# A change to a kernel

A Trainium2 kernel in Tile for eight cores. Each change is traced through the code before it is run; then its result is given, and at the end why.

## The inputs

From the reference program:

~~~python
kernel_name = 'mk_macaron_d1_jaxref_r8_c119d0'
~~~

The reference program's inputs, by name, type and shape, before any split over the cores:

~~~text
L0_attn_hidden_states: bfloat16 [4, 512, 256]
L0_attn_wq_a: bfloat16 [256, 64]
L0_attn_q_a_norm_w: bfloat16 [64]
L0_attn_wq_b: bfloat16 [64, 2048]
L0_attn_wkv_a: bfloat16 [256, 128]
L0_attn_kv_a_norm_w: bfloat16 [64]
L0_attn_wkv_b: bfloat16 [64, 2048]
L0_attn_wo: bfloat16 [1024, 256]
L0_ffn_gate_kernel: bfloat16 [256, 8]
L0_ffn_w0_kernel: bfloat16 [8, 256, 512]
L0_ffn_w1_kernel: bfloat16 [8, 256, 512]
L0_ffn_wo_kernel: bfloat16 [8, 512, 256]
~~~

## The kernel

This version passes the check below. Parts that the changes do not touch are left out, as marked.

~~~python
import contextlib
import functools
import math
import ml_dtypes
import numpy as np
import concourse.bass as bass
from concourse import mybir
from concourse.libnrt import (
    PhysicalAddress,
    get_dma_mask_from_physical,
    logical_to_physical_core_id,
)
P = 128
BF = mybir.dt.bfloat16
F32 = mybir.dt.float32
I32 = mybir.dt.int32
ACT = mybir.ActivationFunctionType
ALU = mybir.AluOpType
NE, EMB, MLP, NH, T = 8, 256, 512, 16, 256
NP = NH // 2
SCALE = 128 ** -0.5
KVW = 512 + 130
CAP = 64
ALL = [list(range(8))]
def input_shard_spec():
    return {"L0_attn_hidden_states": (("core_a", "core_b"), "hbm", None)}
def _rope_tables():
    dim, seq, base, factor, orig = 64, 512, 10000.0, 40.0, 512
    def mscale(scale, m):
        return 1.0 if scale <= 1 else 0.1 * m * math.log(scale) + 1.0
    ex = np.arange(0, dim, 2, dtype=np.float64) / dim
    extra = 1.0 / base**ex
    inter = 1.0 / (factor * base**ex)
    def corr(n):
        return dim * math.log(orig / (n * 2 * math.pi)) / (2 * math.log(base))
# ... lines 36 to 47 left out
def _phys(logical, node):
    return logical_to_physical_core_id(logical, node, trn_type="TRN2")
def kernel(tc, ins, outs):
    nc = tc.nc
    V, S, G, PE, SP = nc.vector, nc.scalar, nc.gpsimd, nc.tensor, nc.sync
    ET = mybir.EngineType
# ... lines 54 to 79 left out
    ):
        peer = ap_.tile([P, KVW], BF, name="peer")
        gat = ap_.tile([P, 8, 2, EMB], BF, name="gat")
        dwarm = wp.tile([P, 512], BF, name="dwarm")
# ... lines 84 to 89 left out
        x_sb = ap_.tile([P, 2, EMB], BF, name="x_sb")
        cst = wp.tile([P, 320], BF, name="cst")
        idb, tri, iota = cst[:, 0:128], cst[:, 128:256], cst[:, 256:320]
        SP.dma_start(out=x_sb[:, 0, :], in_=x_in[0, 0:P])
        wg16 = wp.tile([P, 2, NE], BF, name="wg16")
        S.dma_start(out=x_sb[:, 1, :], in_=x_in[0, P:T])
        S.dma_start(out=cst[:], in_=cst_d[:, :])
        wgf = wp.tile([P, 2, 2, NE], F32, name="wgf")
        ones = wp.tile([P, P], BF, name="ones")
        idf = wp.tile([P, P], F32, name="idf")
        G.memset(ones[:], 1.0)
        w0 = [wp.tile([P, 2, MLP], BF, name=f"w0_{e}") for e in range(NE)]
        w1 = [wp.tile([P, 2, MLP], BF, name=f"w1_{e}") for e in range(NE)]
        wo = [wp.tile([P, 4, EMB], BF, name=f"wo_{e}") for e in range(NE)]
        def load_expert(e):
            SP.dma_start(out=w0[e][:], in_=ins["L0_ffn_w0_kernel"][e].rearrange("(k p) m -> p k m", p=P))
            SP.dma_start(out=w1[e][:], in_=ins["L0_ffn_w1_kernel"][e].rearrange("(k p) m -> p k m", p=P))
            SP.dma_start(out=wo[e][:], in_=ins["L0_ffn_wo_kernel"][e].rearrange("(k p) m -> p k m", p=P))
        wqn = wp.tile([64, NH, 64], BF, name="wqn")
        wqp = wp.tile([64, NH, 64], BF, name="wqp")
        wkn = wp.tile([64, NH, 64], BF, name="wkn")
        wvn = wp.tile([64, NH, 64], BF, name="wvn")
        wao = wp.tile([P, NP, EMB], BF, name="wao")
        wa = wp.tile([P, 2, 256], BF, name="wa")
        nw = wp.tile([P, 2], BF, name="nw")
        ktab = wp.tile([P, 2, 2, 64], F32, name="ktab")
        qtab = wp.tile([P, 2, T], F32, name="qtab")
        SP.dma_start(out=wg16[:], in_=ins["L0_ffn_gate_kernel"].rearrange("(k p) e -> p k e", p=P))
        load_expert(0)
        load_expert(1)
        half = SP.partition_id() % 2
        for e in range(2, NE):
            load_expert(e)
        SP.dma_start(out=nw[0:64, 0:1], in_=ins["L0_attn_q_a_norm_w"][:].unsqueeze(1))
        SP.dma_start(out=nw[0:64, 1:2], in_=ins["L0_attn_kv_a_norm_w"][:].unsqueeze(1))
        SP.dma_start(out=nw[64:128, 1:2], in_=ins["L0_attn_kv_a_norm_w"][:].unsqueeze(1))
        wqb = ins["L0_attn_wq_b"].rearrange("r (h d) -> r h d", h=NH)
        wkvb = ins["L0_attn_wkv_b"].rearrange("r (h d) -> r h d", h=NH)
        SP.dma_start(out=wa[:, :, 0:64], in_=ins["L0_attn_wq_a"].rearrange("(k p) n -> p k n", p=P))
        SP.dma_start(out=wa[:, :, 64:192], in_=ins["L0_attn_wkv_a"].rearrange("(k p) n -> p k n", p=P))
        SP.dma_start(out=wqn[:], in_=wqb[:, :, 0:64])
        SP.dma_start(out=wkn[:], in_=wkvb[:, :, 0:64])
        SP.dma_start(out=wvn[:], in_=wkvb[:, :, 64:128])
        SP.dma_start(out=wqp[:], in_=wqb[:, :, 64:128])
        SP.dma_start(out=ktab[:], in_=ktab_d[bass.ds(half, 1)].rearrange("o p t c d -> (o p) t c d"))
        SP.dma_start(out=qtab[:], in_=qtab_d[bass.ds(half, 1)].rearrange("o p c d -> (o p) c d"))
        SP.dma_start(out=wao[:], in_=ins["L0_attn_wo"].rearrange("(q r) n -> r q n", r=P))
        mhalf = wp.tile([P, 2], F32, name="mhalf")
        eps5 = wp.tile([P, 1], F32, name="eps5")
        dum = wp.tile([P, 8], F32, name="dum")
        kc = wp.tile([P, 2], BF, name="kc")
# ... lines 141 to 143 left out
        V.memset(dum[:], 0.0)
        def table(func, dep):
            S.activation(out=dum[0:1, 0:1], in_=dep, func=func)
        def rsqrt_pool(dst, var, eps):
            ve = wk.tile(list(var.shape), F32, name="ve")
            G.tensor_scalar(out=ve[:], in0=var, scalar1=eps, scalar2=None, op0=ALU.add)
            G.tensor_tensor(out=dst, in0=ve[:], in1=mhalf[:, 0:var.shape[1]], op=ALU.pow)
        def rsqrt_act(dst, var, eps):
            ln = wk.tile(list(var.shape), F32, name="lnv")
            S.activation(out=ln[:], in_=var, func=ACT.Ln, bias=eps[:])
            S.activation(out=dst, in_=ln[:], func=ACT.Exp, scale=-0.5)
        def warm(n, cols=512):
            t = ps.tile([P, 512], F32, name="h")
            for _ in range(n):
                PE.matmul(out=t[:, 0:cols], lhsT=dwarm[:, 0:128], rhs=dwarm[:, 0:cols], start=True, stop=True)
        def ln_stats(src):
            st = wk.tile([P, 6], F32, name="bnst")
            mv = wk.tile([P, 2], F32, name="mv")
            V.bn_stats(out=st[:], in_=src)
            V.bn_aggr(out=mv[:], in_=st[:])
            return mv
        fsl = ap_.tile([P, 2, T], BF, name="fsl")
        fit = ap_.tile([P, 4, T], BF, name="fit")
        fs = ap_.tile([P, 32], F32, name="fs")
        class Ffn:
            def __init__(self, src, tag, final):
                self.src, self.tag, self.final = src, tag, final
                self.acc = [src[:, t, :] for t in range(2)]
                def pair(shape, dt, name):
                    return [ap_.tile(shape, dt, name=f"{name}{tag}{t}") for t in range(2)]
                self.xTT = ap_.tile([P, 2, 2, P], BF, name="xT" + tag)
                self.xT = [self.xTT[:, t] for t in range(2)]
                self.gT = pair([P, 2, P], F32, "gT")
                self.xh = pair([P, EMB], BF, "xh")
                self.cw, self.mkb = pair([P, NE], F32, "cw"), pair([P, NE], BF, "mkb")
                self.oh, self.ohw = pair([P, NE, CAP], BF, "oh"), pair([P, NE, CAP], BF, "ohw")
                self.ohwT = pair([P, 4, P], BF, "ohwT")
                self.its, self.h1, self.ys, self.mv = {}, {}, {}, {}
                self.gt, self.xg, self.yp = {}, {}, {}
                self.sx = None
                self.yp[0] = [wk.tile([P, EMB], BF, name=f"yp{t}") for t in range(2)]
                for t in range(2):
                    G.memset(self.yp[0][t][64 * t:64 * t + 64], 0.0)
            def stats(self, t):
                mv = ln_stats(self.src[:, t, :])
                rstd = wk.tile([P, 2], F32, name="rstd")
                rsqrt_pool(rstd[:, 0:1], mv[:, 1:2], 1e-5)
                self.mv[t] = mv, rstd
            def rhalf(self, t):
                rstd = self.mv[t][1]
                G.tensor_scalar(out=rstd[:, 1:2], in0=rstd[:, 0:1], scalar1=-0.5, scalar2=None, op0=ALU.mult)
            def norm(self, t):
                mv, rstd = self.mv[t]
                V.tensor_scalar(out=self.xh[t][:], in0=self.src[:, t, :], scalar1=mv[:, 0:1], scalar2=rstd[:, 0:1],
                                op0=ALU.subtract, op1=ALU.mult)
            def flip(self, t, cp=None):
                pT = pm.tile([P, 2, P], BF, name="m")
                for k in range(2):
                    PE.transpose(out=pT[:, k, :], in_=self.xh[t][:, k * P:(k + 1) * P], identity=idb)
                (cp or V.tensor_copy)(out=self.xT[t], in_=pT[:])
            def gate_t(self, t, cp):
                pT = pm.tile([P, 2, P], self.src.dtype, name="m")
                for k in range(2):
                    PE.transpose(out=pT[:, k, :], in_=self.src[:, t, k * P:(k + 1) * P], identity=idb if self.src.dtype == BF else idf[:])
                cp(out=self.gT[t][:], in_=pT[:])
            def gate_mm(self, t):
                lgp = self.gt[t] = pm.tile([P, NE], F32, name="m")
                for k in range(2):
                    PE.matmul(out=lgp[:], lhsT=self.gT[t][:, k, :], rhs=wgf[:, t, k, :], start=(k == 0), stop=(k == 1))
            def gate_a(self, t):
                m8 = wk.tile([P, 8], F32, name="m8")
                V.max(out=m8[:], in_=self.gt[t][:])
                self.gt[t] = self.gt[t], m8
            def gate_b(self, t):
                lg, m8 = self.gt[t]
                V.tensor_scalar(out=self.mkb[t][:], in0=lg[:], scalar1=m8[:, 1:2], scalar2=0.25, op0=ALU.is_ge, op1=ALU.mult)
                rstd = self.mv[t][1]
                nb = wk.tile([P, 1], F32, name="nb")
                V.tensor_scalar(out=nb[:], in0=m8[:, 0:1], scalar1=m8[:, 1:2], scalar2=rstd[:, 1:2], op0=ALU.add, op1=ALU.mult)
                th = wk.tile([P, NE], F32, name="th")
                S.activation(out=th[:], in_=lg[:], func=ACT.Tanh, bias=nb[:], scale=rstd[:, 0:1])
                self.gt[t] = th
            def gate_p(self, t):
                pos = pm.tile([P, NE], F32, name="m")
                PE.matmul(out=pos[:], lhsT=tri, rhs=self.mkb[t][:], start=True, stop=True)
                self.gt[t] = self.gt[t], pos
            def gate_c(self, t):
                th, pos = self.gt[t]
                pm_ = wk.tile([P, NE], BF, name="posm")
                V.scalar_tensor_tensor(out=pm_[:], in0=self.mkb[t][:], scalar=-128.0, in1=pos[:], op0=ALU.mult, op1=ALU.add)
                self.gt[t] = th, pm_
            def gate_w(self, t):
                V.scalar_tensor_tensor(out=self.cw[t][:], in0=self.gt[t][0][:], scalar=1.0, in1=self.mkb[t][:], op0=ALU.add, op1=ALU.mult)
            def gate_d(self, t):
                V.tensor_tensor(out=self.oh[t][:], in0=iota.unsqueeze(1).to_broadcast([P, NE, CAP]),
                                in1=self.gt[t][1][:].unsqueeze(2).to_broadcast([P, NE, CAP]), op=ALU.is_equal)
            def gate_e(self, t):
                G.tensor_tensor(out=self.ohw[t][:], in0=self.oh[t][:],
                                in1=self.cw[t][:].unsqueeze(2).to_broadcast([P, NE, CAP]), op=ALU.mult)
            def flip_oh(self, t):
                pT = pm.tile([P, 4, P], BF, name="m")
                for p in range(4):
                    PE.transpose(out=pT[:, p, :], in_=self.ohw[t][:, 2 * p:2 * p + 2, :].rearrange("p a b -> p (a b)"), identity=idb)
                V.tensor_copy(out=self.ohwT[t][:], in_=pT[:])
            def _hid(self, key, e, rhs, mid=None):
                for w, wt in enumerate((w0[e], w1[e])):
                    hp = ps.tile([P, 4, P], F32, name="h")
                    for m in range(4):
                        for k in range(2):
                            PE.matmul(out=hp[:, m, :], lhsT=wt[:, k, m * P:(m + 1) * P], rhs=rhs(k),
                                      start=(k == 0), stop=(k == 1))
                    if w == 0:
                        sl = self.sl = wk.tile([P, 4, P], BF, name="sl")
                        S.activation(out=sl[:], in_=hp[:], func=ACT.Silu)
                        if mid is not None:
                            mid()
                self.h1[key] = hp, sl
            def hid(self, e, t, mid=None):
                self._hid((e, t), e, lambda k: self.xT[t][:, k, :], mid)
            def mul(self, *key):
                hp, sl = self.h1.pop(key)
                it = self.its[key] = wk.tile([P, 4, P], BF, name="it")
                V.tensor_tensor(out=it[:], in0=hp[:], in1=sl[:], op=ALU.mult)
            def proj(self, *key):
                it = self.its.pop(key)
                y = self.ys[key] = pm.tile([P, EMB], F32, name="m")
                for m in range(4):
                    PE.matmul(out=y[:], lhsT=it[:, m, :], rhs=wo[key[0]][:, m, :], start=(m == 0), stop=(m == 3))
            def add(self, e, t):
                y = self.ys.pop((e, t))
                dst = wk.tile([P, EMB], F32, name="accs")
                col = e ^ t
                V.scalar_tensor_tensor(out=dst[:], in0=y[:], scalar=self.cw[t][:, col:col + 1], in1=self.acc[t],
                                       op0=ALU.mult, op1=ALU.add)
                self.acc[t] = dst[:]
            def gather(self, p):
                xg = pm.tile([P, 2, 2, P], F32, name="m")
                first = 1 if p == 0 else 0
                for t in range(2):
                    for k in range(2):
                        for i in range(first, 2):
                            off = (i ^ t) * CAP
                            PE.matmul(out=xg[:, i, k, off:off + CAP], lhsT=self.xh[t][:, k * P:(k + 1) * P],
                                      rhs=self.oh[t][:, 2 * p + (i ^ t), :], start=True, stop=True)
                x = self.xg[p] = wk.tile([P, 2, 2, P], BF, name="xgs")
                S.copy(out=x[:, first:2], in_=xg[:, first:2])
            def shid(self, e):
                p, i = e // 2, e % 2
                self._hid((e,), e, lambda k: self.xg[p][:, i, k, :])
            def yout(self, e):
                p, i = e // 2, e % 2
                y = self.ys.pop((e,))
                if i == 0:
                    self.yp[p] = [wk.tile([P, EMB], BF, name=f"yp{t}") for t in range(2)]
                yp = self.yp[p]
                cp = S.copy if e == 7 else V.tensor_copy
                cp(out=yp[1 - i][64:128], in_=y[64:128])
                cp(out=yp[i][0:64], in_=y[0:64])
            def scatter(self, p):
                if p == 0:
                    self.sx = pm.tile([P, 2, EMB], F32, name="m")
                for t in range(2):
                    PE.matmul(out=self.sx[:, t, :], lhsT=self.ohwT[t][:, p, :], rhs=self.yp[p][t][:],
                              start=(p == 0 and t == 0), stop=(p == 3), skip_group_check=True)
            def finish(self, t):
                V.tensor_tensor(out=self.final[:, t, :], in0=self.sx[:, t, :], in1=self.acc[t], op=ALU.add)
            def flag(self, bad=None):
                fl = pm.tile([1, 48], F32, name="m")
                n = 14
                for lo, t, c0, c1 in ((0, 0, 1, 8), (7, 1, 2, 8), (13, 1, 0, 1)):
                    PE.matmul(out=fl[:, lo:lo + c1 - c0], lhsT=kc[:, 0:1], rhs=self.mkb[t][:, c0:c1], start=True, stop=True)
                if bad is not None:
                    n = 46
                    PE.matmul(out=fl[:, 14:46], lhsT=kc[:, 1:2], rhs=bad, start=True, stop=True)
                fi = ap_.tile([1, 1], I32, name="flag" + self.tag)
                V.tensor_reduce(out=fi[:], in_=fl[:, 0:n], axis=mybir.AxisListType.X, op=ALU.max)
                return fi
            def dense(self, experts, clear):
                hp = [[ps.tile([P, 2, T], F32, name="h") for _ in range(2)] for _ in range(2)]
# ... lines 323 to 363 left out
            def sum_sx(self, t):
                dst = wk.tile([P, EMB], F32, name="accs")
                V.tensor_tensor(out=dst[:], in0=self.sx[:, t, :], in1=self.acc[t], op=ALU.add)
                self.acc[t] = dst[:]
            def add_fin(self, e, t):
                col = e ^ t
                V.scalar_tensor_tensor(out=self.final[:, t, :], in0=self.ys.pop((e, t))[:], scalar=self.cw[t][:, col:col + 1],
                                       in1=self.acc[t], op0=ALU.mult, op1=ALU.add)
            def sparse(self, hooks):
                def flow(e):
                    self.shid(e)
                    self.mul(e)
                def down(e):
                    self.proj(e)
                    self.yout(e)
                def hook(k):
                    for fn in hooks.get(k, ()):
                        fn()
                flow(1)
                hook(1)
                self.gather(1)
                flow(2)
                hook(2)
                down(1)
                flow(3)
                hook(3)
                self.gather(2)
                self.scatter(0)
                down(2)
                flow(4)
                hook(4)
                down(3)
                flow(5)
                hook(5)
                self.gather(3)
                self.scatter(1)
                down(4)
                flow(6)
                hook(6)
                down(5)
                flow(7)
                self.scatter(2)
                hook(7)
                down(6)
                down(7)
                hook(8)
                self.scatter(3)
        qsc = wp.tile([64, 1], F32, name="qsc")
        ksc = wp.tile([P, 2], F32, name="ksc")
        vsc = wp.tile([P, 1], F32, name="vsc")
        WB = wp.tile([64, NH, 32, 2], BF, name="WB")
        WkBD = wp.tile([P, NP, 128], BF, name="WkBD")
        WvBD = wp.tile([P, NP, 128], BF, name="WvBD")
        WqT = wp.tile([P, NP, 64], BF, name="WqT")
        WS = wp.tile([64, NP, 128], BF, name="WS")
        Wvo = wp.tile([P, NP, EMB], BF, name="Wvo")
        def prep_pool():
            G.memset(eps5[:], 1e-5)
            G.memset(WkBD[:], 0.0)
            G.memset(WvBD[:], 0.0)
            G.memset(ksc[:], 1.0)
            G.tensor_scalar(out=qsc[:], in0=nw[0:64, 0:1], scalar1=8.0 * SCALE, scalar2=None, op0=ALU.mult)
            G.tensor_scalar(out=vsc[:], in0=nw[:, 1:2], scalar1=8.0, scalar2=None, op0=ALU.mult)
            G.tensor_scalar(out=ksc[64:128, 0:1], in0=nw[64:128, 1:2], scalar1=8.0, scalar2=None, op0=ALU.mult)
            G.tensor_scalar(out=ksc[0:64, 1:2], in0=nw[0:64, 1:2], scalar1=8.0, scalar2=None, op0=ALU.mult)
        def prep_wa():
            raw = wa[:, :, 128:192].rearrange("p k (j o) -> p k j o", o=2)
            rot = wa[:, :, 192:256].rearrange("p k (j o) -> p k j o", o=2)
            G.tensor_scalar(out=rot[:, :, :, 0], in0=raw[:, :, :, 1], scalar1=-1.0, scalar2=None, op0=ALU.mult)
            G.tensor_copy(out=rot[:, :, :, 1], in_=raw[:, :, :, 0])
        def prep_wb():
            qpe = wqp[:].rearrange("r h (j o) -> r h j o", o=2)
            G.tensor_scalar(out=WB[:, :, :, 0], in0=qpe[:, :, :, 1], scalar1=-1.0, scalar2=None, op0=ALU.mult)
            G.tensor_copy(out=WB[:, :, :, 1], in_=qpe[:, :, :, 0])
        def prep_flip(src):
            tq = ps.tile([P, NP, 64], BF, name="h")
            for q in range(NP):
                PE.transpose(out=tq[:, q, :], in_=src[:, 2 * q:2 * q + 2, :].rearrange("r h d -> r (h d)"), identity=idb[0:64, 0:64])
            return tq
        def prep_bd(tq, dst, swap, cps):
            cps[0](out=dst[0:64, :, swap:swap + 64], in_=tq[0:64])
            cps[1](out=dst[64:128, :, 64 - swap:128 - swap], in_=tq[64:128])
        def prep_ws(g):
            mp = ps.tile([64, 4, 128], F32, name="h")
            for q in range(4):
                PE.matmul(out=mp[:, q, :], lhsT=WqT[:, g * 4 + q, :], rhs=WkBD[:, g * 4 + q, :], start=True, stop=True)
            S.copy(out=WS[:, g * 4:g * 4 + 4, :], in_=mp[:])
        def prep_wvo(g, act):
            vp = ps.tile([P, 2, EMB], F32, name="h")
            for q in range(2):
                PE.matmul(out=vp[:, q, :], lhsT=WvBD[:, g * 2 + q, :], rhs=wao[:, g * 2 + q, :], start=True, stop=True)
            if act:
                S.activation(out=Wvo[:, g * 2:g * 2 + 2, :], in_=vp[:], func=ACT.Copy, scale=vsc[:])
            else:
                V.tensor_scalar(out=Wvo[:, g * 2:g * 2 + 2, :], in0=vp[:], scalar1=vsc[:], scalar2=None, op0=ALU.mult)
        table(ACT.Silu, dum[0:1, 1:2])
        x1 = ap_.tile([P, 2, EMB], F32, name="x1")
        f1 = Ffn(x_sb, "a", x1)
# ... lines 462 to 468 left out
        wsum = pm.tile([P, NE], F32, name="m")
# ... lines 470 to 472 left out
        V.scalar_tensor_tensor(out=wgf[:, 0], in0=wsum[:].unsqueeze(1).to_broadcast([P, 2, NE]), scalar=-1.0 / EMB, in1=wg16[:],
                               op0=ALU.mult, op1=ALU.add)
# ... lines 475 to 480 left out
        f1.gate_mm(0)
        f1.flip(1, S.copy)
        f1.gate_mm(1)
        f1.gate_a(0)
        f1.hid(0, 0, mid=lambda: (f1.gate_b(0), f1.gate_p(0)))
        f1.gate_a(1)
        f1.gate_b(1)
        f1.gate_p(1)
        f1.hid(0, 1)
        f1.gate_c(0)
        f1.gate_c(1)
        f1.gate_d(0)
        f1.gate_d(1)
        f1.mul(0, 0)
        f1.gate_w(0)
        f1.gate_w(1)
        f1.gate_e(0)
        f1.gate_e(1)
        G.tensor_copy(out=idf[:], in_=idb)
        f1.gather(0)
        f1.proj(0, 0)
        f1.mul(0, 1)
        f1.proj(0, 1)
        fl1 = f1.flag()
        f1.add(0, 0)
        prep_pool()
        x2T = ap_.tile([P, 2, 2, P], BF, name="x2T")
        mine = ap_.tile([P, KVW], BF, name="mine")
        cm = mine[:, 512:642].rearrange("p (t c) -> p t c", t=2)
        keyT = mine[:, 0:512].rearrange("p (h k) -> p h k", h=2)
        qcp = ap_.tile([P, 2, 64], BF, name="qcp")
        kcat = ap_.tile([P, 2, 192], BF, name="kcat")
        kAB = ap_.tile([P, 2, 2, 64], F32, name="kAB")
        qlT = ap_.tile([64, 2, P], BF, name="qlT")
        ssq = ap_.tile([P, 2, 2], F32, name="ssq")
        rst = ap_.tile([P, 2, 2], F32, name="rst")
        junk = ap_.tile([P, 2, 2, 64], F32, name="junk")
        xc = ap_.tile([P, 2, EMB], BF, name="xc")
        lats, latp, mv2, rs2, st2, epq, lnv = {}, {}, {}, {}, {}, {}, {}
        G.memset(cm[:, :, 64:65], 1.0)
        def lat_aggr(t):
            mv2[t] = mv = wk.tile([P, 2], F32, name="mv")
            V.bn_aggr(out=mv[:], in_=st2[t][:])
            rs2[t] = wk.tile([P, 1], F32, name="rs2")
            rsqrt_pool(rs2[t][:], mv[:, 1:2], 1e-5)
            epq[t] = wk.tile([P, 1], F32, name="epq")
            G.tensor_scalar(out=epq[t][:], in0=mv[:, 1:2], scalar1=1e-5, scalar2=64e-6, op0=ALU.add, op1=ALU.mult)
        def lat_center(t):
            V.tensor_scalar(out=xc[:, t, :], in0=x1[:, t, :], scalar1=mv2[t][:, 0:1], scalar2=None, op0=ALU.subtract)
        def lat_stats(t):
            st2[t] = wk.tile([P, 6], F32, name="bnst")
            V.bn_stats(out=st2[t][:], in_=x1[:, t, :])
        def lat_flip(t):
            pT = pm.tile([P, 2, P], BF, name="m")
            for k in range(2):
                PE.transpose(out=pT[:, k, :], in_=xc[:, t, k * P:(k + 1) * P], identity=idb)
            V.tensor_copy(out=x2T[:, t], in_=pT[:])
        def lat_mm(t):
            lq = lats[t] = pm.tile([P, P], F32, name="m")
            lp = latp[t] = ps.tile([P, 2, 64], F32, name="h")
            for k in range(2):
                PE.matmul(out=lq[:], lhsT=x2T[:, t, k, :], rhs=wa[:, k, 0:128], start=(k == 0), stop=(k == 1))
            for k in range(2):
                PE.matmul(out=lp[:].rearrange("p c d -> p (c d)"), lhsT=x2T[:, t, k, :], rhs=wa[:, k, 128:256], start=(k == 0), stop=(k == 1))
        def lat_sq(t):
            for i in range(2):
                S.activation(out=junk[:, t, i], in_=lats[t][:, i * 64:i * 64 + 64], func=ACT.Square, accum_out=ssq[:, t, i:i + 1])
        def lat_ln(t):
            lnv[t] = wk.tile([P, 2], F32, name="lnv")
            S.activation(out=lnv[t][:], in_=ssq[:, t, :], func=ACT.Ln, bias=epq[t][:])
        def lat_exp(t):
            S.activation(out=rst[:, t, :], in_=lnv[t][:], func=ACT.Exp, scale=-0.5)
        def lat_pe(t):
            V.scalar_tensor_tensor(out=kAB[:, t], in0=latp[t][:], scalar=rs2[t][:], in1=ktab[:, t], op0=ALU.mult, op1=ALU.mult)
        def lat_pa(t):
            V.tensor_tensor(out=kcat[:, t, :].rearrange("p (a d) -> p a d", d=64)[:, 0:3:2, :],
                            in0=kAB[:, t, 0:1, :].to_broadcast([P, 2, 64]), in1=kAB[:, t, 1:2, :].to_broadcast([P, 2, 64]), op=ALU.add)
        def lat_scale_q(t):
            S.activation(out=qcp[:, t, :], in_=lats[t][:, 0:64], func=ACT.Copy, scale=rst[:, t, 0:1])
        def lat_scale_k(t):
            V.tensor_scalar(out=kcat[:, t, 64:128], in0=lats[t][:, 64:128], scalar1=rst[:, t, 1:2], scalar2=None, op0=ALU.mult)
        def lat_cm(t):
            S.copy(out=cm[:, t, 0:64], in_=kcat[:, t, 64:128])
        def lat_k(t, act):
            kT = pm.tile([P, 2, P], BF, name="m")
            PE.transpose(out=kT[:, 0, :], in_=kcat[:, t, 0:128], identity=idb)
            PE.transpose(out=kT[:, 1, :], in_=kcat[:, t, 64:192], identity=idb)
            for h in range(2):
                dst = keyT[:, h, t * P:(t + 1) * P]
                if act:
                    S.activation(out=dst, in_=kT[:, h, :], func=ACT.Copy, scale=ksc[:, h:h + 1])
                else:
                    V.tensor_scalar(out=dst, in0=kT[:, h, :], scalar1=ksc[:, h:h + 1], scalar2=None, op0=ALU.mult)
        def lat_q(t):
            qT = pm.tile([64, P], BF, name="m")
            PE.transpose(out=qT[:], in_=qcp[:, t, :], identity=idb)
            S.activation(out=qlT[:, t, :], in_=qT[:], func=ACT.Copy, scale=qsc[:])
        def guard1():
            rv1 = nc.values_load(fl1[0:1, 0:1], engines=[ET.PE, ET.Activation, ET.DVE])
            for lo, hi in ((1, 5), (5, 8)):
                with tc.If(rv1 > CAP, preferred_fallthrough_block=False):
                    f1.dense(range(lo, hi), hi == 8)
                    S.preload_act_table_set("natural_log_exp_and_others")
        fl = {}
        def flips(**kw):
            for k, w in kw.items():
                fl[k] = prep_flip(w)
        hooks1 = {
            1: [lambda: f1.add(0, 1), lambda: f1.flip_oh(0)],
            2: [lambda: f1.flip_oh(1)],
            7: [lambda: S.preload_act_table_set("natural_log_exp_and_others"), lambda: flips(q=wqn)],
            8: [lambda: flips(k=wkn, v=wvn),
                lambda: S.copy(out=WqT[:], in_=fl["q"][:]),
                lambda: prep_bd(fl["k"], WkBD, 64, (S.copy, S.copy)),
                lambda: prep_bd(fl["v"], WvBD, 0, (S.copy, S.copy))],
        }
        prep_wa()
        prep_wb()
        f1.sparse(hooks1)
        guard1()
        f1.finish(0)
        lat_stats(0)
        f1.finish(1)
        lat_stats(1)
        qt = ap_.tile([P, 2, 2, NP, P], BF, name="qt")
        ex = {}
        ctxT = [ap_.tile([P, NP, P], BF, name=f"ctxT{t}") for t in range(2)]
        rcs = ap_.tile([P, 8, 4], F32, name="rcs")
        rcl = ap_.tile([P, 32], F32, name="rcl")
        bad = ap_.tile([P, 32], BF, name="bad")
        x2 = ap_.tile([P, 2, EMB], F32, name="x2")
        ctxn = {}
        def qprep(u, add_eng, cp_act=False):
            t, g = u // 4, u % 4
            rb = pm.tile([P, 2, 2, P], F32, name="m")
            sp_ = pm.tile([P, 2, P], F32, name="m")
            for p in range(2):
                q = 2 * g + p
                PE.matmul(out=rb[:, p, 0, :], lhsT=wqp[:, 2 * q:2 * q + 2, :].rearrange("r h d -> r (h d)"), rhs=qlT[:, t, :], start=True, stop=True)
                PE.matmul(out=rb[:, p, 1, :], lhsT=WB[:, 2 * q:2 * q + 2].rearrange("r h j o -> r (h j o)"), rhs=qlT[:, t, :], start=True, stop=True)
            for p in range(2):
                PE.matmul(out=sp_[:, p, :], lhsT=WS[:, 2 * g + p, :], rhs=qlT[:, t, :], start=True, stop=True)
            tt = wk.tile([P, 2, 2, P], BF, name="tt")
            V.tensor_tensor(out=tt[:], in0=rb[:], in1=qtab[:, :, t * P:(t + 1) * P].unsqueeze(1).to_broadcast([P, 2, 2, P]), op=ALU.mult)
            gs = slice(2 * g, 2 * g + 2)
            cp = S.copy if cp_act else V.tensor_copy
            cp(out=qt[0:64, t, 1, gs, :], in_=sp_[0:64])
            cp(out=qt[64:128, t, 0, gs, :], in_=sp_[64:128])
            add_eng.tensor_tensor(out=qt[64:128, t, 1, gs, :], in0=tt[64:128, :, 0, :], in1=tt[64:128, :, 1, :], op=ALU.add)
            add_eng.tensor_tensor(out=qt[0:64, t, 0, gs, :], in0=tt[0:64, :, 0, :], in1=tt[0:64, :, 1, :], op=ALU.add)
        def score(u, s, kv):
            t, g = u // 4, u % 4
            x = ex[u, s] = wk.tile([P, 2, 2, 2, P], BF, name=f"ex{s}")
            for kt in range(2):
                sc = ps.tile([P, 2, 2, P], F32, name="h")
                for h in range(2):
                    PE.matmul(out=sc[:, h], lhsT=kv[:, h * T + kt * P:h * T + (kt + 1) * P],
                              rhs=qt[:, t, h, 2 * g:2 * g + 2, :], start=True, stop=True)
                S.activation(out=x[:, kt], in_=sc[:], func=ACT.Exp)
        def ctx(u):
            cx = pm.tile([P, 2, 2, 65], F32, name="m")
            for p in range(2):
                for h in range(2):
                    for j in range(4):
                        kv = (mine, peer)[j // 2]
                        PE.matmul(out=cx[:, p, h, :], lhsT=ex[u, j // 2][:, j % 2, h, p, :],
                                  rhs=kv[:, 512 + (j % 2) * 65:512 + (j % 2) * 65 + 65],
                                  start=(j == 0), stop=(j == 3))
            rc = rcs[:, u, :].rearrange("p (a b c) -> p a b c", a=2, b=2)
            V.reciprocal(out=rc, in_=cx[:, :, :, 64:65])
            cn = ctxn[u] = wk.tile([P, 2, 2, 64], BF, name="ctxn")
            V.tensor_tensor(out=cn[:], in0=cx[:, :, :, 0:64], in1=rc.to_broadcast([P, 2, 2, 64]), op=ALU.mult)
        def flipc(u):
            t, g = u // 4, u % 4
            cT = pm.tile([P, 2, P], BF, name="m")
            for p in range(2):
                PE.transpose(out=cT[:, p, :], in_=ctxn[u][:, p].rearrange("p h d -> p (h d)"), identity=idb)
            V.tensor_copy(out=ctxT[t][:, 2 * g:2 * g + 2, :], in_=cT[:])
        aos = {}
        def wvo(t, g0, g1):
            if g0 == 0:
                aos[t] = pm.tile([P, EMB], F32, name="m")
            for q in range(2 * g0, 2 * g1):
                PE.matmul(out=aos[t][:], lhsT=ctxT[t][:, q, :], rhs=Wvo[:, q, :], start=(q == 0), stop=(q == NP - 1))
            if g1 == 4:
                V.tensor_tensor(out=x2[:, t, :], in0=aos[t][:], in1=x1[:, t, :], op=ALU.add)
        def exact_attention(sc, tp):
            fx = fsl[:].rearrange("p a (b c) -> p (a b) c", c=P)
            fxT = fit[:, 0:2, :].rearrange("p a (b c) -> p (a b) c", c=P)
            fc = ap_.tile([P, 2, 64], BF, name="fc")
            fm = ap_.tile([P, 2], F32, name="fm")
            for t in range(2):
                for q in range(NP):
                    for h in range(2):
# ... lines 675 to 678 left out
                        S.activation(out=fx, in_=sc[:].rearrange("p a b -> p (a b)").rearrange("p (j k) -> p j k", k=P),
                                     func=ACT.Exp, bias=fm[:, 0:1])
                        for j in range(4):
                            PE.transpose(out=tp[:, j, :], in_=fx[:, j, :], identity=idb)
                        V.tensor_copy(out=fxT, in_=tp[:])
                        for j in range(4):
                            c0 = 512 + (j % 2) * 65
                            PE.matmul(out=sc[:, 0, 0:65], lhsT=fxT[:, j, :], rhs=(mine, peer)[j // 2][:, c0:c0 + 65],
                                      start=(j == 0), stop=(j == 3))
                        V.reciprocal(out=fm[:, 1:2], in_=sc[:, 0, 64:65])
                        V.tensor_scalar(out=fc[:, h, :], in0=sc[:, 0, 0:64], scalar1=fm[:, 1:2], scalar2=None, op0=ALU.mult)
                    PE.transpose(out=tp[:, 0, :], in_=fc[:].rearrange("p h d -> p (h d)"), identity=idb)
                    V.tensor_copy(out=ctxT[t][:, q, :], in_=tp[:, 0, :])
                for q in range(NP):
                    PE.matmul(out=sc[:, 1, :], lhsT=ctxT[t][:, q, :], rhs=Wvo[:, q, :], start=(q == 0), stop=(q == NP - 1))
                V.tensor_tensor(out=x2[:, t, :], in0=sc[:, 1, :], in1=x1[:, t, :], op=ALU.add)
        prep_ws(0)
        prep_ws(1)
        lat_aggr(0)
        lat_center(0)
        lat_aggr(1)
        lat_center(1)
        lat_flip(0)
        lat_flip(1)
        lat_mm(0)
        lat_mm(1)
        lat_sq(0)
        lat_pe(0)
        lat_sq(1)
        lat_pe(1)
        lat_ln(0)
        lat_pa(0)
        lat_ln(1)
        lat_pa(1)
        lat_exp(0)
        lat_exp(1)
        lat_scale_q(0)
        lat_scale_k(0)
        lat_scale_k(1)
        lat_scale_q(1)
        warm(2)
        lat_q(0)
        lat_k(0, False)
        lat_k(1, True)
        qprep(0, V, True)
        lat_cm(0)
        lat_cm(1)
        for arm in tc.SwitchCoreId([ET.Pool], n=512):
            lg_ = arm.logical
            r = lg_ % 8
            dst = _phys(lg_ - r + (r ^ 1), arm.node_id_4)
            pa = PhysicalAddress.from_phys(dst, node_id=arm.node_id_4)
            mask = get_dma_mask_from_physical(int(arm) % 128, dst)
            cc.remote_dma(peer[:], mine[:], remote_sem=rv_kv, pid=pa.pnc, routing_id=arm.pa.rid, dma_engine_mask=mask)
        cc.wait_inc(rv_kv, 16, acquire=[peer[:]])
        lat_q(1)
        score(0, 0, mine)
        qprep(1, V, True)
        prep_wvo(0, True)
        qprep(2, G)
        score(1, 0, mine)
        prep_wvo(1, True)
        qprep(3, G)
        fin = gat[:, 0]
        f2 = Ffn(x2, "b", fin)
        for u in range(7):
            if u + 2 < 8:
                score(u + 2, 0, mine)
            if u + 4 < 8:
                qprep(u + 4, G)
            score(u, 1, peer)
            if u >= 1:
                ctx(u - 1)
            if u >= 2:
                flipc(u - 2)
            if u in (3, 4):
                prep_wvo(u - 1, False)
            if u == 5:
                wvo(0, 0, 4)
                f2.stats(0)
                f2.rhalf(0)
                f2.gate_t(0, V.tensor_copy)
            if u == 6:
                f2.norm(0)
                f2.gate_mm(0)
        score(7, 1, peer)
        table(ACT.Silu, ex[7, 1][0:1, 1, 0, 0, 0:1])
        flipc(5)
        ctx(6)
        f2.gate_a(0)
        f2.flip(0)
        f2.gate_b(0)
        ctx(7)
        wvo(1, 0, 2)
        flipc(6)
        f2.gate_p(0)
        f2.hid(0, 0, mid=lambda: (wvo(1, 2, 3), flipc(7)))
        f2.gate_c(0)
        wvo(1, 3, 4)
        f2.gate_t(1, S.copy)
        f2.gate_d(0)
        f2.gate_w(0)
        f2.gate_e(0)
        rflat = rcs[:].rearrange("p a b -> p (a b)")
        G.tensor_scalar(out=rcl[:], in0=rflat, scalar1=1e-20, scalar2=1e20, op0=ALU.max, op1=ALU.min)
        f2.stats(1)
        f2.rhalf(1)
        f2.gate_mm(1)
        f2.gate_a(1)
        f2.gate_b(1)
        f2.gate_p(1)
        f2.mul(0, 0)
        f2.gate_c(1)
        f2.gate_d(1)
        f2.norm(1)
        f2.proj(0, 0)
        f2.gate_w(1)
        f2.gate_e(1)
        f2.gather(0)
        f2.flip(1)
        V.tensor_tensor(out=bad[:], in0=rcl[:], in1=rflat, op=ALU.not_equal)
        f2.add(0, 0)
        fl2 = f2.flag(bad[:])
        f2.sparse({
            1: [lambda: f2.flip_oh(0)],
            2: [lambda: f2.flip_oh(1)],
            7: [lambda: f2.hid(0, 1), lambda: f2.mul(0, 1)],
        })
        f2.proj(0, 1)
        rv2 = nc.values_load(fl2[0:1, 0:1], engines=[ET.PE, ET.Activation, ET.DVE])
        with tc.If(rv2 > CAP, preferred_fallthrough_block=False):
            sc, tp = ps.tile([P, 2, T], F32, name="h"), ps.tile([P, 4, P], BF, name="h")
            exact_attention(sc, tp)
            f2.regate(0, tp, sc)
            f2.regate(1, tp, sc)
            f2.dense(range(NE), True)
            V.memset(f2.ys[0, 1][:], 0.0)
        f2.finish(0)
        f2.sum_sx(1)
        f2.add_fin(0, 1)
# ... lines 819 to 835 left out
        SP.dma_start(out=ov[:, :, 0], in_=gat[:, :, 0, :])
        S.dma_start(out=ov[:, :, 1], in_=gat[:, :, 1, :])
~~~

## The check

Each version is built for the chip and then run in the instruction-level simulator with its race detector on. The run must end, and the outputs must be finite and agree with the reference within bounds. A version can fail by a data race, a semaphore race, a deadlock, NaN or inf, wrong values, a read of memory that it has not written, or a refusal by the build. The simulator fills memory that was never written with NaN and refuses most reads of bytes that still belong to an earlier tile. Tile gives a tile its slot at its first write; tiles of one tag take their slots in the order in which the code first writes them, while other ready work may be reordered; a deadlock over slots is found when the kernel is built.

## Change 1, to the kernel above

~~~diff
--- before.py
+++ after.py
@@ -120,9 +120,6 @@
         half = SP.partition_id() % 2
         for e in range(2, NE):
             load_expert(e)
-        SP.dma_start(out=nw[0:64, 0:1], in_=ins["L0_attn_q_a_norm_w"][:].unsqueeze(1))
-        SP.dma_start(out=nw[0:64, 1:2], in_=ins["L0_attn_kv_a_norm_w"][:].unsqueeze(1))
-        SP.dma_start(out=nw[64:128, 1:2], in_=ins["L0_attn_kv_a_norm_w"][:].unsqueeze(1))
         wqb = ins["L0_attn_wq_b"].rearrange("r (h d) -> r h d", h=NH)
         wkvb = ins["L0_attn_wkv_b"].rearrange("r (h d) -> r h d", h=NH)
         SP.dma_start(out=wa[:, :, 0:64], in_=ins["L0_attn_wq_a"].rearrange("(k p) n -> p k n", p=P))
@@ -130,6 +127,9 @@
         SP.dma_start(out=wqn[:], in_=wqb[:, :, 0:64])
         SP.dma_start(out=wkn[:], in_=wkvb[:, :, 0:64])
         SP.dma_start(out=wvn[:], in_=wkvb[:, :, 64:128])
+        SP.dma_start(out=nw[0:64, 0:1], in_=ins["L0_attn_q_a_norm_w"][:].unsqueeze(1))
+        SP.dma_start(out=nw[0:64, 1:2], in_=ins["L0_attn_kv_a_norm_w"][:].unsqueeze(1))
+        SP.dma_start(out=nw[64:128, 1:2], in_=ins["L0_attn_kv_a_norm_w"][:].unsqueeze(1))
         SP.dma_start(out=wqp[:], in_=wqb[:, :, 64:128])
         SP.dma_start(out=ktab[:], in_=ktab_d[bass.ds(half, 1)].rearrange("o p t c d -> (o p) t c d"))
         SP.dma_start(out=qtab[:], in_=qtab_d[bass.ds(half, 1)].rearrange("o p c d -> (o p) c d"))
@@ -179,8 +179,9 @@
                 self.oh, self.ohw = pair([P, NE, CAP], BF, "oh"), pair([P, NE, CAP], BF, "ohw")
                 self.ohwT = pair([P, 4, P], BF, "ohwT")
                 self.its, self.h1, self.ys, self.mv = {}, {}, {}, {}
-                self.gt, self.xg, self.yp = {}, {}, {}
+                self.gt, self.xg, self.yp, self.th = {}, {}, {}, {}
                 self.sx = None
+                self.itp = [ap_.tile([P, 4, P], BF, name=f"itp{e}") if final is not None and tag == "b" else None for e in range(NE)]
                 self.yp[0] = [wk.tile([P, EMB], BF, name=f"yp{t}") for t in range(2)]
                 for t in range(2):
                     G.memset(self.yp[0][t][64 * t:64 * t + 64], 0.0)
@@ -214,29 +215,34 @@
                 m8 = wk.tile([P, 8], F32, name="m8")
                 V.max(out=m8[:], in_=self.gt[t][:])
                 self.gt[t] = self.gt[t], m8
-            def gate_b(self, t):
+            def gate_b(self, t, th=True):
                 lg, m8 = self.gt[t]
                 V.tensor_scalar(out=self.mkb[t][:], in0=lg[:], scalar1=m8[:, 1:2], scalar2=0.25, op0=ALU.is_ge, op1=ALU.mult)
+                self.lgm = getattr(self, "lgm", {})
+                self.lgm[t] = lg, m8
+                if th:
+                    self.gate_th(t)
+            def gate_th(self, t):
+                lg, m8 = self.lgm[t]
                 rstd = self.mv[t][1]
                 nb = wk.tile([P, 1], F32, name="nb")
                 V.tensor_scalar(out=nb[:], in0=m8[:, 0:1], scalar1=m8[:, 1:2], scalar2=rstd[:, 1:2], op0=ALU.add, op1=ALU.mult)
-                th = wk.tile([P, NE], F32, name="th")
-                S.activation(out=th[:], in_=lg[:], func=ACT.Tanh, bias=nb[:], scale=rstd[:, 0:1])
-                self.gt[t] = th
+                self.th[t] = wk.tile([P, NE], F32, name="th")
+                S.activation(out=self.th[t][:], in_=lg[:], func=ACT.Tanh, bias=nb[:], scale=rstd[:, 0:1])
             def gate_p(self, t):
                 pos = pm.tile([P, NE], F32, name="m")
                 PE.matmul(out=pos[:], lhsT=tri, rhs=self.mkb[t][:], start=True, stop=True)
-                self.gt[t] = self.gt[t], pos
+                self.gt[t] = pos
             def gate_c(self, t):
-                th, pos = self.gt[t]
+                pos = self.gt[t]
                 pm_ = wk.tile([P, NE], BF, name="posm")
                 V.scalar_tensor_tensor(out=pm_[:], in0=self.mkb[t][:], scalar=-128.0, in1=pos[:], op0=ALU.mult, op1=ALU.add)
-                self.gt[t] = th, pm_
+                self.gt[t] = pm_
             def gate_w(self, t):
-                V.scalar_tensor_tensor(out=self.cw[t][:], in0=self.gt[t][0][:], scalar=1.0, in1=self.mkb[t][:], op0=ALU.add, op1=ALU.mult)
+                V.scalar_tensor_tensor(out=self.cw[t][:], in0=self.th[t][:], scalar=1.0, in1=self.mkb[t][:], op0=ALU.add, op1=ALU.mult)
             def gate_d(self, t):
                 V.tensor_tensor(out=self.oh[t][:], in0=iota.unsqueeze(1).to_broadcast([P, NE, CAP]),
-                                in1=self.gt[t][1][:].unsqueeze(2).to_broadcast([P, NE, CAP]), op=ALU.is_equal)
+                                in1=self.gt[t][:].unsqueeze(2).to_broadcast([P, NE, CAP]), op=ALU.is_equal)
             def gate_e(self, t):
                 G.tensor_tensor(out=self.ohw[t][:], in0=self.oh[t][:],
                                 in1=self.cw[t][:].unsqueeze(2).to_broadcast([P, NE, CAP]), op=ALU.mult)
@@ -290,6 +296,32 @@
             def shid(self, e):
                 p, i = e // 2, e % 2
                 self._hid((e,), e, lambda k: self.xg[p][:, i, k, :])
+            def gatherh(self, p, t):
+                xg = pm.tile([P, 2, 2, CAP], F32, name="m")
+                first = 1 if p == 0 else 0
+                for k in range(2):
+                    for i in range(first, 2):
+                        PE.matmul(out=xg[:, i, k, :], lhsT=self.xh[t][:, k * P:(k + 1) * P],
+                                  rhs=self.oh[t][:, 2 * p + (i ^ t), :], start=True, stop=True)
+                x = self.xg[p, t] = wk.tile([P, 2, 2, CAP], BF, name="xgh")
+                S.copy(out=x[:, first:2], in_=xg[:, first:2])
+            def flowh(self, e, t):
+                p, i = e // 2, e % 2
+                hp = ps.tile([P, 2, 4, CAP], F32, name="h")
+                for w, wt in enumerate((w0[e], w1[e])):
+                    for m in range(4):
+                        for k in range(2):
+                            PE.matmul(out=hp[:, w, m, :], lhsT=wt[:, k, m * P:(m + 1) * P], rhs=self.xg[p, t][:, i, k, :],
+                                      start=(k == 0), stop=(k == 1))
+                sl = wk.tile([P, 4, CAP], BF, name="slh")
+                S.activation(out=sl[:], in_=hp[:, 0], func=ACT.Silu)
+                self.h1[e, t, "h"] = hp, sl
+            def mulh(self, e, t):
+                hp, sl = self.h1.pop((e, t, "h"))
+                if (e,) not in self.its:
+                    self.its[e,] = self.itp[e]
+                off = (e % 2 ^ t) * CAP
+                V.tensor_tensor(out=self.its[e,][:, :, off:off + CAP], in0=hp[:, 1], in1=sl[:], op=ALU.mult)
             def yout(self, e):
                 p, i = e // 2, e % 2
                 y = self.ys.pop((e,))
@@ -379,9 +411,9 @@
                 def hook(k):
                     for fn in hooks.get(k, ()):
                         fn()
+                self.gather(1)
                 flow(1)
                 hook(1)
-                self.gather(1)
                 flow(2)
                 hook(2)
                 down(1)
@@ -498,11 +530,7 @@
         f1.gate_e(1)
         G.tensor_copy(out=idf[:], in_=idb)
         f1.gather(0)
-        f1.proj(0, 0)
-        f1.mul(0, 1)
-        f1.proj(0, 1)
         fl1 = f1.flag()
-        f1.add(0, 0)
         prep_pool()
         x2T = ap_.tile([P, 2, 2, P], BF, name="x2T")
         mine = ap_.tile([P, KVW], BF, name="mine")
@@ -586,21 +614,21 @@
             for k, w in kw.items():
                 fl[k] = prep_flip(w)
         hooks1 = {
-            1: [lambda: f1.add(0, 1), lambda: f1.flip_oh(0)],
-            2: [lambda: f1.flip_oh(1)],
-            7: [lambda: S.preload_act_table_set("natural_log_exp_and_others"), lambda: flips(q=wqn)],
-            8: [lambda: flips(k=wkn, v=wvn),
+            1: [lambda: f1.proj(0, 0), lambda: f1.mul(0, 1), lambda: f1.flip_oh(0), lambda: f1.proj(0, 1)],
+            2: [lambda: f1.add(0, 0), lambda: f1.flip_oh(1)],
+            3: [lambda: f1.add(0, 1)],
+            7: [lambda: S.preload_act_table_set("natural_log_exp_and_others")],
+            8: [lambda: flips(q=wqn, k=wkn, v=wvn),
                 lambda: S.copy(out=WqT[:], in_=fl["q"][:]),
                 lambda: prep_bd(fl["k"], WkBD, 64, (S.copy, S.copy)),
-                lambda: prep_bd(fl["v"], WvBD, 0, (S.copy, S.copy))],
+                lambda: prep_bd(fl["v"], WvBD, 0, (V.tensor_copy, V.tensor_copy))],
         }
         prep_wa()
-        prep_wb()
         f1.sparse(hooks1)
         guard1()
         f1.finish(0)
+        f1.finish(1)
         lat_stats(0)
-        f1.finish(1)
         lat_stats(1)
         qt = ap_.tile([P, 2, 2, NP, P], BF, name="qt")
         ex = {}
@@ -695,32 +723,33 @@
         prep_ws(0)
         prep_ws(1)
         lat_aggr(0)
+        lat_aggr(1)
         lat_center(0)
-        lat_aggr(1)
         lat_center(1)
         lat_flip(0)
         lat_flip(1)
         lat_mm(0)
         lat_mm(1)
+        prep_wb()
         lat_sq(0)
         lat_pe(0)
-        lat_sq(1)
-        lat_pe(1)
         lat_ln(0)
         lat_pa(0)
+        lat_exp(0)
+        lat_sq(1)
+        lat_scale_q(0)
+        lat_pe(1)
+        lat_scale_k(0)
         lat_ln(1)
         lat_pa(1)
-        lat_exp(0)
         lat_exp(1)
-        lat_scale_q(0)
-        lat_scale_k(0)
+        lat_scale_q(1)
         lat_scale_k(1)
-        lat_scale_q(1)
         warm(2)
         lat_q(0)
         lat_k(0, False)
+        qprep(0, V, True)
         lat_k(1, True)
-        qprep(0, V, True)
         lat_cm(0)
         lat_cm(1)
         for arm in tc.SwitchCoreId([ET.Pool], n=512):
@@ -731,24 +760,24 @@
             mask = get_dma_mask_from_physical(int(arm) % 128, dst)
             cc.remote_dma(peer[:], mine[:], remote_sem=rv_kv, pid=pa.pnc, routing_id=arm.pa.rid, dma_engine_mask=mask)
         cc.wait_inc(rv_kv, 16, acquire=[peer[:]])
+        qprep(1, V, True)
+        score(0, 0, mine)
         lat_q(1)
-        score(0, 0, mine)
-        qprep(1, V, True)
-        prep_wvo(0, True)
         qprep(2, G)
         score(1, 0, mine)
+        prep_wvo(0, True)
+        score(0, 1, peer)
+        qprep(3, V)
         prep_wvo(1, True)
-        qprep(3, G)
         fin = gat[:, 0]
         f2 = Ffn(x2, "b", fin)
-        for u in range(7):
-            if u + 2 < 8:
-                score(u + 2, 0, mine)
-            if u + 4 < 8:
-                qprep(u + 4, G)
+        for u in range(1, 8):
+            if u + 1 < 8:
+                score(u + 1, 0, mine)
+            if u + 3 < 8:
+                qprep(u + 3, G if u % 2 else V)
+            ctx(u - 1)
             score(u, 1, peer)
-            if u >= 1:
-                ctx(u - 1)
             if u >= 2:
                 flipc(u - 2)
             if u in (3, 4):
@@ -761,50 +790,102 @@
             if u == 6:
                 f2.norm(0)
                 f2.gate_mm(0)
-        score(7, 1, peer)
+                f2.gate_a(0)
+                f2.gate_b(0, False)
+                f2.gate_p(0)
         table(ACT.Silu, ex[7, 1][0:1, 1, 0, 0, 0:1])
-        flipc(5)
-        ctx(6)
-        f2.gate_a(0)
+        f2.gate_th(0)
+        f2.gate_c(0)
+        f2.gate_d(0)
         f2.flip(0)
-        f2.gate_b(0)
         ctx(7)
-        wvo(1, 0, 2)
         flipc(6)
-        f2.gate_p(0)
-        f2.hid(0, 0, mid=lambda: (wvo(1, 2, 3), flipc(7)))
-        f2.gate_c(0)
+        f2.gate_w(0)
+        f2.gate_e(0)
+        wvo(1, 0, 3)
+        f2.gatherh(0, 0)
+        flipc(7)
+        f2.hid(0, 0)
         wvo(1, 3, 4)
         f2.gate_t(1, S.copy)
-        f2.gate_d(0)
-        f2.gate_w(0)
-        f2.gate_e(0)
+        f2.stats(1)
+        f2.rhalf(1)
+        f2.gatherh(1, 0)
+        f2.mul(0, 0)
+        f2.flowh(1, 0)
+        f2.gate_mm(1)
+        f2.gate_a(1)
+        f2.gate_b(1, False)
+        f2.gate_p(1)
+        f2.flowh(2, 0)
+        f2.mulh(1, 0)
+        f2.gate_c(1)
+        f2.norm(1)
+        f2.gate_d(1)
+        f2.gate_th(1)
+        f2.flowh(3, 0)
+        f2.gatherh(2, 0)
+        f2.proj(0, 0)
+        f2.mulh(2, 0)
+        f2.mulh(3, 0)
+        f2.gatherh(0, 1)
+        f2.flowh(4, 0)
+        f2.flip_oh(0)
+        f2.gatherh(3, 0)
+        f2.flowh(1, 1)
+        f2.mulh(4, 0)
+        f2.mulh(1, 1)
+        f2.flowh(5, 0)
+        f2.gate_w(1)
+        f2.gate_e(1)
+        f2.gatherh(1, 1)
+        f2.proj(1)
+        f2.mulh(5, 0)
+        f2.yout(1)
+        f2.flowh(6, 0)
+        f2.flip(1)
+        f2.flowh(2, 1)
+        f2.mulh(6, 0)
+        f2.mulh(2, 1)
+        f2.add(0, 0)
         rflat = rcs[:].rearrange("p a b -> p (a b)")
         G.tensor_scalar(out=rcl[:], in0=rflat, scalar1=1e-20, scalar2=1e20, op0=ALU.max, op1=ALU.min)
-        f2.stats(1)
-        f2.rhalf(1)
-        f2.gate_mm(1)
-        f2.gate_a(1)
-        f2.gate_b(1)
-        f2.gate_p(1)
-        f2.mul(0, 0)
-        f2.gate_c(1)
-        f2.gate_d(1)
-        f2.norm(1)
-        f2.proj(0, 0)
-        f2.gate_w(1)
-        f2.gate_e(1)
-        f2.gather(0)
-        f2.flip(1)
         V.tensor_tensor(out=bad[:], in0=rcl[:], in1=rflat, op=ALU.not_equal)
-        f2.add(0, 0)
+        f2.flowh(7, 0)
+        f2.flip_oh(1)
+        f2.flowh(3, 1)
+        f2.proj(2)
+        f2.mulh(7, 0)
+        f2.mulh(3, 1)
+        f2.yout(2)
         fl2 = f2.flag(bad[:])
-        f2.sparse({
-            1: [lambda: f2.flip_oh(0)],
-            2: [lambda: f2.flip_oh(1)],
-            7: [lambda: f2.hid(0, 1), lambda: f2.mul(0, 1)],
-        })
+        f2.gatherh(2, 1)
+        f2.scatter(0)
+        f2.proj(3)
+        f2.yout(3)
+        f2.flowh(4, 1)
+        f2.gatherh(3, 1)
+        f2.mulh(4, 1)
+        f2.flowh(5, 1)
+        f2.scatter(1)
+        f2.proj(4)
+        f2.mulh(5, 1)
+        f2.yout(4)
+        f2.flowh(6, 1)
+        f2.proj(5)
+        f2.mulh(6, 1)
+        f2.yout(5)
+        f2.flowh(7, 1)
+        f2.proj(6)
+        f2.mulh(7, 1)
+        f2.hid(0, 1)
+        f2.scatter(2)
+        f2.yout(6)
+        f2.proj(7)
+        f2.mul(0, 1)
+        f2.yout(7)
         f2.proj(0, 1)
+        f2.scatter(3)
         rv2 = nc.values_load(fl2[0:1, 0:1], engines=[ET.PE, ET.Activation, ET.DVE])
         with tc.If(rv2 > CAP, preferred_fallthrough_block=False):
             sc, tp = ps.tile([P, 2, T], F32, name="h"), ps.tile([P, 4, P], BF, name="h")
~~~

### Trace

1. Hunks in order.
 - The three `nw` loads move below `wvn`.
 - `Ffn.__init__` gains `self.th` and eight `itp{e}` tiles ([P,4,P] BF, 1 KiB each, tag "b" only).
 - `gate_b` splits, keeping `lg, m8` in `lgm`; `gate_th` does the Tanh; `gt` now holds only `pos`, then `pm_`.
 - New `gatherh` (tags "m", "xgh"), `flowh` ("h", "slh") and `mulh` (into `itp`).
 - `sparse` does `gather(1)` before `flow(1)`.
 - f1's `proj(0,0)`, `mul(0,1)`, `proj(0,1)` and `add(0,0)` become hooks; the three flips sit in hook 8; v's copies go to V.
 - `prep_wb` and the lat steps are reordered; scores shift by one unit; f2's sparse pass is written out in t-halves.

2. `nw`: readers are in `prep_pool` (`qsc`, `vsc`, `ksc`), called after f1's gates. All three writes still precede them in the code. `vsc` reads `nw[:, 1:2]`, covered by the loads on 0:64 and 64:128. Closed.

3. Gate state. Does any printed reader still expect the old tuple? `gate_a` leaves (lg, m8); `gate_b` unpacks it and stores `lgm`; `gate_p` sets `gt = pos`; `gate_c` reads pos and sets `gt = pm_`; `gate_d` reads `self.gt[t][:]`; `gate_w` reads `self.th[t]`. In f1, `gate_b` with th=True writes th before `gate_w`. In f2, `gate_th(0)` precedes `gate_w(0)` and `gate_th(1)` precedes `gate_w(1)`. The Tanh scalars need `rhalf`: t=0 at u==5, t=1 right after `stats(1)`. `regate` is left out and may touch `gt`; nothing printed decides that.

4. f1 hooks, tag "h". hid(0,0) and hid(0,1) leave their second `hp` live; `mul(0,0)` frees one. `flow(1)` then adds two while (0,1)'s is held until hook 1: three live. The passing code already holds b00, a01, b01 before `mul(0,0)`, also three. Tag "it": it00 waits for `proj(0,0)`, it1 is written by `mul(1)`, then it01 after `proj(0,0)` frees it00: two live. Then `mul(2)` writes it2 with it1 live; it01 was read by `proj(0,1)`: two again, as the old `flow(2)` had. Tag "sl": sl01 and sl1, two.

5. f1, tag "m": y00, pT, y01 are live in hook 1, three. `add(0,0)` frees y00 before `flip_oh(1)`'s pT, and then y01, pT, y1 stand. Does three exceed the pool, whose size is left out? The passing f2 held pos0 (gate_p to gate_c) and aos[1] (open until wvo(1,3,4)) while `flipc(7)` wrote a cT, so three were already needed. Tag "xgs": `gather(1)` with xg[0] live makes two; `gather(2)` comes after `flow(3)`, so xg[1] is finished with.

6. Hook 8: q, k and v flips are three "h" tiles. The passing order also flipped k and v before copying q, hence three. V reading the bf16 PSUM tile into SBUF is legal (the Trainium skill, PSUM: VectorE may read any dtype). `WvBD`'s memset is in `prep_pool`, earlier.

7. Attention order. `prep_wb` comes before `qprep(0)`, the first WB reader. `lat_exp(0)` precedes scale_q(0) and scale_k(0); `lat_exp(1)` precedes those of t=1. `qprep(1)` uses `qlT[:, 0]` only, so its place before `lat_q(1)` is sound. Loop u=1: score(2,0) (qprep 2 done), qprep(4) after lat_q(1), ctx(0) with ex[0,0] and ex[0,1] both written before the loop, score(1,1). u=4: score(5,0), qprep(7), ctx(3). u=7: no new score at s=0, ctx(6), score(7,1), flipc(5). Live ex0 at the write of score(u+1,0): u-1, u, u+1, one fewer than before. score(0,1) reads `peer` after `cc.wait_inc(..., acquire=[peer[:]])`.
 `wvo(0,0,4)` at u=5 needs flipc(0..3); flipc(3) runs in that trip first. `wvo(1,0,3)` needs flipc(4..6), all before it; the last group follows flipc(7).

8. The hold on lg0 and pos0. From u==6, lg0 and pos0 stay in "m" while ctx(6) and flipc(5) take tiles. Can it jam? cx6 is freed by V's reciprocal and multiply, and cT5 by its copy, neither behind `gate_th(0)`; three slots suffice. Afterwards lg0 and pos0 are freed before `flip(0)`.

9. gatherh and flowh by numbers. p=0: first=1, only i=1 is written and copied, and expert 1 reads i=1. For t=1, expert i uses `oh[1][:, 2p+(i^1)]`, as `gather` did. `mulh` off for e=1: t=0 gives 64, t=1 gives 0; for e=2: 0 and 64. `yout(1)` puts y[64:128] in yp[0] and y[0:64] in yp[1]; `yout(2)` puts y[0:64] in yp[0]. Both match.
 `hp` is 2·4·64 fp32 = 2 KiB, exactly one bank. Each k-pair is adjacent, so a later start clears bits only of finished groups; the skill's PSUM page says bits, not data, are cleared. Silu is issued after all 16 matmuls. `mulh` has one PSUM input, which is legal.

10. Is each `itp` half written before its proj? proj(1) follows mulh(1,0) and mulh(1,1); proj(2) follows (2,1); proj(3) follows mulh(3,1); proj(4) mulh(4,1); proj(5) mulh(5,1), proj(6) mulh(6,1), proj(7) mulh(7,1). Key `(e,)` is what `proj(e)` pops.

11. Slots in f2. "xgh": at gatherh(3,0), (2,0) and (0,1) are live. Even with two slots, (0,1)'s last reader is PE's flowh(1,1), whose matmuls do not depend on the blocked ACT copy. "slh" peaks at two live, and "h" with it. `yp`: yout(2) now first-writes yp[1] before scatter(0), needing two slots. wk is declared in lines left out, but "it" already needed two live tiles (mul(2) before down(1)) under the same pool with no per-tile setting. yout(4) follows scatter(1), and yout(6) follows scatter(2).
 "m": y00 is held until `add(0,0)`, over one or two transient tiles. Later sx and y01 stay, as before.

12. xh[1] (`norm(1)`) and oh[1] (`gate_d(1)`) precede gatherh(0,1); both flip_oh calls precede scatter(0); flip(1) precedes hid(0,1); `bad` precedes `flag`; `ys[0,1]` exists for the memset in the If. itp adds 8 KiB; the weights w0, w1 and wo total 48 KiB.

13. Weighing. No printed line yields a fault. The riskiest new access is `proj(e)` reading an `itp` tile built from two half writes; it is closed by `off = (e % 2 ^ t) * CAP` with both mulh calls earlier. Residual doubt lies in the unseen `regate` and pool sizes. The forecast is a pass.

Verdict before the run: it passes the check (chance of passing: 80 in 100).

### Result

The version passed the check.

## Why change 1 passed

A near version deadlocked:

~~~text
concourse.bass_interp.DeadlockException: Deadlock detected!
Tile h_722 (needed by I-721, BassTileConditionalBlock from kernel.py::609) is waiting for a slot of tag 'h' (without tag= or offset=, a tile's tag is its name) of pool 'ps' (bufs=4); only 1 of that tag's slots is held (by h_702), but this control-flow block can't start until as many are free as its body uses.
If the tiles on a line above must be live at the same time, raise bufs= for their tag or give some of them another tag.
Core 0, ins I-847, BassTileConditionalBlock from kernel.py::609 deadlocked waiting for instruction I-746, InstMatmult from kernel.py::367 to complete in instruction I-847
[cut]
~~~

From that version to this one:

~~~diff
--- before.py
+++ after.py
@@ -622,5 +622,5 @@
                 lambda: S.copy(out=WqT[:], in_=fl["q"][:]),
                 lambda: prep_bd(fl["k"], WkBD, 64, (S.copy, S.copy)),
-                ],
+                lambda: prep_bd(fl["v"], WvBD, 0, (V.tensor_copy, V.tensor_copy))],
         }
         prep_wa()
@@ -753,5 +753,4 @@
         lat_cm(0)
         lat_cm(1)
-        prep_bd(fl["v"], WvBD, 0, (S.copy, S.copy))
         for arm in tc.SwitchCoreId([ET.Pool], n=512):
             lg_ = arm.logical
~~~

The place most easily broken is the handover of "h" slots to `guard1`. Its `tc.If` body calls `f1.dense`, which makes `hp = [[ps.tile([P, 2, T], F32, name="h") for _ in range(2)] for _ in range(2)]`: four tiles. Hook 8 runs just before it and makes three "h" tiles with `flips(q=wqn, k=wkn, v=wvn)`.

The deciding rule comes from the message: pool `ps` has `bufs=4`, and the block "can't start until as many are free as its body uses". One flip tile still waiting for a reader written after the If is therefore enough to jam it.

In this version all readers stand in the same hook: `S.copy(out=WqT[:], ...)`, `prep_bd` for k on ACT, and `prep_bd(fl["v"], WvBD, 0, (V.tensor_copy, V.tensor_copy))`. None of them depends on the If, so all three slots come free.

The near version leaves that last line out of hook 8 and puts `prep_bd(fl["v"], ...)` after `lat_cm(1)`, beyond `guard1`. Its message names one held slot, `h_702`, and a conditional block at line 609. Counted from the hunk headers, line 609 is the `with tc.If(rv1 > CAP, ...)` of `guard1`, and `fl["v"]` is the only printed "h" tile written before it whose reader is written after it. The block waits for that slot, while the copies that would release it stand behind the block. The passing kernel was protected by the same placement, with `S.copy`. The build finds this, so no program results.

On a chip. No chip run of this version is shown, and a pass in the simulator leaves that open.

The trace in hindsight. The pass was forecast without the real risk. Step 6 counted the three flip tiles and saw v's copies move to V, but never asked what `guard1`, which runs next, needs: four free "h" slots, so all three flips must be read before it. Step 13 named the `itp` halves as riskiest instead; that access is sound, but the near failure lay elsewhere.

No step misreads the code, but step 11 says too much with "already needed": tiles that are live together in the written order need not be so when scheduled, since a ready reader such as `proj(1)` may run earlier and free its slot. Steps 5, 8 and 11 rested on unseen pool sizes, and steps 3 and 13 on the left-out `regate`; the pass settles those doubts for the build and the simulator run. `ps` having four slots is now shown by the message.

To carry over. When a reader of a pooled tile is moved across a Tile conditional block, count the slots of that tag the block's body uses against the pool's bufs, and, where it uses them all, check that every tile of the tag written before the block and not used in its body also has its last reader before it.
